# A change to a kernel

A Trainium2 kernel in raw Bass. Each change is traced through the code before it is run; then its result is given, and at the end why.

## The inputs

From the reference program:

~~~python
kernel_name = 'mk_decoder_postln_d2_seqx_r4_3867a3'
~~~

The reference program's inputs, by name, type and shape:

~~~text
x: float32 [4, 512, 512]
ctx_512: float32 [4, 512, 128]
L0_attn_Wq: float32 [512, 512]
L0_attn_bq: float32 [512]
L0_attn_Wk: float32 [512, 512]
L0_attn_bk: float32 [512]
L0_attn_Wv: float32 [512, 512]
L0_attn_bv: float32 [512]
L0_attn_Wo: float32 [512, 512]
L0_attn_bo: float32 [512]
L0_ffn_w_gate: float32 [2048, 512]
L0_ffn_w_up: float32 [2048, 512]
L0_ffn_w_down: float32 [512, 2048]
L1_attn_Wq: float32 [512, 512]
L1_attn_bq: float32 [512]
L1_attn_Wk: float32 [512, 512]
L1_attn_bk: float32 [512]
L1_attn_Wv: float32 [512, 512]
L1_attn_bv: float32 [512]
L1_attn_Wo: float32 [512, 512]
L1_attn_bo: float32 [512]
L1_xattn_Wq: float32 [128, 128]
L1_xattn_Wk: float32 [128, 128]
L1_xattn_gamma_raw: float32 []
L1_ffn_router_w: float32 [16, 512]
L1_ffn_router_bias: float32 [16]
L1_ffn_Wu: float32 [16, 512, 256]
L1_ffn_Wg: float32 [16, 512, 256]
L1_ffn_Wd: float32 [16, 256, 512]
L1_ffn_Su: float32 [1, 512, 512]
L1_ffn_Sg: float32 [1, 512, 512]
L1_ffn_Sd: float32 [1, 512, 512]
~~~

## The kernel

This version passes the check below. Parts that the changes do not touch are left out, as marked.

~~~python
import concourse.bass as bass
from concourse import mybir
from contextlib import ExitStack
F32 = mybir.dt.float32
F32R = mybir.dt.float32r
BF16 = mybir.dt.bfloat16
U32 = mybir.dt.uint32
I32 = mybir.dt.int32
ALU = mybir.AluOpType
ACT = mybir.ActivationFunctionType
AX = mybir.AxisListType
P = 128
NB = 4
S = 512
D = 512
# ... lines 16 to 19 left out
MAGIC = 12582912.0
# ... lines 21 to 41 left out
def rstd_steps(nc, stats, mean, var, y, a):
    v = nc.vector
    even, odd = stats[:, :, 0:3], stats[:, :, 3:6]
    yield v.tensor_tensor(mean, even[:, :, 1], odd[:, :, 1], ALU.add)
    yield v.tensor_tensor(a, even[:, :, 1], odd[:, :, 1], ALU.subtract)
    yield v.tensor_tensor(var, even[:, :, 2], odd[:, :, 2], ALU.add)
    yield v.tensor_scalar(mean, mean, 0.5, None, ALU.mult)
    yield v.tensor_tensor(a, a, a, ALU.mult)
    yield v.tensor_scalar(var, var, 1.0 / D, LN_EPS, ALU.mult, ALU.add)
    yield v.scalar_tensor_tensor(out=var, in0=a, scalar=0.25, in1=var, op0=ALU.mult, op1=ALU.add)
    yield v.tensor_scalar(a.bitcast(I32), var.bitcast(I32), 1, None, ALU.logical_shift_right)
    yield v.tensor_scalar(y.bitcast(I32), a.bitcast(I32), -1.0, 1597463007.0, ALU.mult, ALU.add)
    for _ in range(4):
        yield v.tensor_tensor(a, y, y, ALU.mult)
        yield v.tensor_tensor(a, a, var, ALU.mult)
        yield v.tensor_scalar(a, a, -0.5, 1.5, ALU.mult, ALU.add)
# ... lines 58 to 65 left out
def emit_layernorm(nc, step, z, out, t):
    for inst in moment_steps(nc, t, z):
        step(inst)
    for i in range(NT):
        step(nc.vector.tensor_scalar(out[:, i, :], z[:, i, :], t["mean"][:, i:i + 1], t["rstd"][:, i:i + 1],
                                     ALU.subtract, ALU.mult))
# ... lines 72 to 76 left out
def stage_self_attention(nc, tag, X, C, wts, bias_qk, bias_rows, x_src=None):
# ... lines 78 to 83 left out
    pe, ve, ac, gp = nc.tensor, nc.vector, nc.scalar, nc.gpsimd
    ctx = ExitStack()
    with ctx:
# ... lines 87 to 198 left out
        def _(pool):
# ... lines 200 to 204 left out
            def apply_norm(b):
                pool.wait_ge(residual, NT * (b + 1))
                pool.wait_ge(moments, MOMENTS * (b + 1))
                for i in range(NT):
                    gp.tensor_scalar(X[:, b, i, :], X[:, b, i, :], ln["mean"][:, i:i + 1], ln["rstd"][:, i:i + 1],
                                     ALU.subtract, ALU.mult).then_inc(applied, 1)
            stack(pool, 0, (1, 3))
            stack(pool, 1, (1, 3))
            for n in range(GROUPS):
# ... lines 214 to 216 left out
                if g == 1:
                    pool.wait_ge(m_free, drained("v", (b, 1, 1)))
                    for i in range(NT):
                        gp.tensor_tensor(X[:, b, i, :], X[:, b, i, :], BR[:, 1, :], ALU.add).then_inc(residual, 1)
# ... lines 221 to 272 left out
        def _(dve):
# ... lines 274 to 285 left out
            for x in plan:
                if x[0] == "W":
                    w = x[1]
                    dve.wait_ge(w_hi, w + 1)
                    ve.tensor_tensor(WL[:, w].rearrange("p k n -> p (k n)"),
                                     WS[w % 2].rearrange("p k n -> p (k n)"),
                                     WH[:, w].bitcast(F32).rearrange("p k n -> p (k n)"),
                                     ALU.subtract).then_inc(w_lo, 1)
                elif x[0] == "M":
# ... lines 295 to 301 left out
                    if kind == "xt":
                        dve.wait_ge(hi_done, hi_at[arg] + 1)
                        ks = slice(2 * arg[1], 2 * arg[1] + 2)
                        last = ve.tensor_tensor(XTL[:, ks, :].rearrange("p k s -> p (k s)"), m[:],
                                                XTH[:, ks, :].bitcast(F32).rearrange("p k s -> p (k s)"),
                                                ALU.subtract)
                    elif kind == "v":
# ... lines 309 to 312 left out
                        last = ve.tensor_tensor(V[:, 2 * pair:2 * pair + 2, cols],
                                                m[:, 0:BANK].rearrange("p (i d) -> p i d", i=2),
                                                BR[:, 0:1, cols].to_broadcast([P, 2, D // 2]), ALU.add)
                    elif kind == "qk":
                        c = arg % G
                        dve.wait_ge(qk_hi, 2 * arg + 1)
                        ve.scalar_tensor_tensor(out=HL[:, 0, :], in0=m[:, 0:BANK], scalar=BQK[:, 0, c:c + 1],
                                                in1=HL[:, 1, :].bitcast(F32), op0=ALU.add, op1=ALU.subtract)
                        dve.wait_ge(qk_hi, 2 * arg + 2)
                        last = ve.scalar_tensor_tensor(out=HL[:, 3, :], in0=m[:, BANK:], scalar=BQK[:, 1, c:c + 1],
                                                       in1=HL[:, 2, :].bitcast(F32), op0=ALU.add, op1=ALU.subtract)
# ... lines 324 to 335 left out
                    elif kind == "out":
# ... lines 337 to 339 left out
                        last = ve.tensor_tensor(x_rows, m[:], x_rows, ALU.add)
# ... lines 341 to 351 left out
                elif x[0] == "R":
                    n = x[1]
                    dve.wait_ge(at_hi, n + 1)
                    ve.tensor_tensor(ATL[:, n % G, :], AQ[:], ATH[:, n % G, :].bitcast(F32),
                                     ALU.subtract).then_inc(at_lo, 1)
# ... lines 357 to 363 left out
            for i in range(NT):
                step(ve.tensor_scalar(X[:, b, i, :], X[:, b, i, :], ln["mean"][:, i:i + 1], ln["rstd"][:, i:i + 1],
                                      ALU.subtract, ALU.mult))
# ... lines 367 to 477 left out
def stage_cross_attention(nc, X, C, A):
# ... lines 479 to 487 left out
    pe, ve, ac, gp = nc.tensor, nc.vector, nc.scalar, nc.gpsimd
    ctx = ExitStack()
    with ctx:
# ... lines 491 to 617 left out
        def _(pool):
# ... lines 619 to 625 left out
            for b in range(NB - 1):
                pool.wait_ge(m_free, drained("turn", KV * b + KV - 1))
                gp.tensor_tensor(Z[b % 2][:], Z[b % 2][:], X[:, b, :, :], ALU.add).then_inc(added, 1)
                pool.wait_ge(moments, MOMENTS * (b + 1))
                for i in range(NT):
                    gp.tensor_scalar(X[:, b, i, :], Z[b % 2][:, i, :], ln["mean"][:, i:i + 1], ln["rstd"][:, i:i + 1],
                                     ALU.subtract, ALU.mult).then_inc(applied, 1)
# ... lines 633 to 670 left out
        def _(dve):
            dve.wait_ge(ctx_hi, 1)
            ve.tensor_tensor(CL[:].rearrange("p b s -> p (b s)"), CT[:].rearrange("p b s -> p (b s)"),
                             CH[:].bitcast(F32).rearrange("p b s -> p (b s)"), ALU.subtract).then_inc(ctx_lo, 1)
# ... lines 675 to 688 left out
            for n, x in enumerate(m_units):
# ... lines 690 to 692 left out
                if kind == "xt":
# ... lines 694 to 698 left out
                    ve.tensor_tensor(XTL[:, ks, :].rearrange("p k s -> p (k s)"), m[:],
                                     XTH[:, ks, :].bitcast(F32).rearrange("p k s -> p (k s)"),
                                     ALU.subtract).then_inc(m_free, 1)
# ... lines 702 to 730 left out
            step(ve.tensor_tensor(z[:], z[:], X[:, b, :, :], ALU.add))
            for _ in pending:
                pass
            for i in range(NT):
                step(ve.tensor_scalar(X[:, b, i, :], z[:, i, :], ln["mean"][:, i:i + 1], ln["rstd"][:, i:i + 1],
                                      ALU.subtract, ALU.mult))
# ... lines 737 to 789 left out
                    for h in range(4):
                        last = pe.matmul(O[VW * h:VW * (h + 1), :], V[:, (g // KV) % 2, j, g % KV, :],
                                         PT[:, j, h, :], start=(j == 0), stop=(j == NT - 1))
                    last.then_inc(pv_full, 1)
def stage_ffn(nc, X, C, A):
    F = 2048
    FC = F // P
    NTILE = NB * NT
    QB, EPS = 128.0, 1e-5
    CW = F ** -0.5
    pe, ve, ac, gp = nc.tensor, nc.vector, nc.scalar, nc.gpsimd
    ctx = ExitStack()
    with ctx:
        sb = lambda n, s, d: ctx.enter_context(nc.sbuf_tensor(f"ffn_{n}", s, d))
        ps = lambda n, w: ctx.enter_context(nc.psum_tensor(f"ffn_{n}", [P, w], F32))
        sem = own_semaphores(nc, ctx, f"ffn")
        XF = X[:].rearrange("p b i d -> p (b i) d")
        WG = sb("WG", [P, KC, F], BF16)
        WU = sb("WU", [P, KC, F], BF16)
        WD = sb("WD", [P, FC, D], BF16)
        HM = sb("HM", [P, 2, 2 * P], F32R)
        XQF = sb("XQF", [P, D], F32)
        XQ = sb("XQ", [P, D], BF16)
        XQT = sb("XQT", [P, KC, P], BF16)
        SG = sb("SG", [P, 2, BANK], F32)
        YQ = sb("YQ", [P, F], BF16)
        YQT = sb("YQT", [P, FC, P], BF16)
        small = lambda n, w: sb(n, [P, w], F32)
        xscale, gscale, uscale = small("xscale", NTILE), small("gscale", NTILE), small("uscale", NTILE)
        xmax = small("xmax", NTILE)
        wsum, wmean, thr, nthr = small("wsum", 3), small("wmean", 3), small("thr", 3), small("nthr", 3)
        ymax, yinv, yscale, deq = small("ymax", 1), small("yinv", 1), small("yscale", 1), small("deq", 1)
        magic = small("magic", 1)
        ones = sb("ones", [P, P], F32)
        stats = sb("stats", [P, NTILE, 6], F32)
        mean, var, rstd, tmp = (small(n, NTILE) for n in ("mean", "var", "rstd", "tmp"))
        RAW = [sb(f"RAW{i}", [P, 8192], F32) for i in range(2)]
        INT = RAW[1][:, 0:F]
        Y4 = RAW[1][:, F:2 * F]
        Y = RAW[1][:, 2 * F:3 * F]
        S13 = RAW[1][:, 3 * F:3 * F + 1024]
        Y2 = RAW[0][:, 0:F]
        SIGN = RAW[1][:, 0:2 * BANK].rearrange("p (c n) -> p c n", c=2)
        ITH = sb("ITH", [P, FC, P], F32R)
        ITL = sb("ITL", [P, FC, P], F32R)
        GU = ps("GU", 2 * BANK)
        TT = ps("TT", 2 * BANK)
        R = [ps(f"R{i}", 2 * BANK) for i in range(2)]
        w_in, w_abs, w_sum, w_mean, w_cut, w_made = (sem(n) for n in ("w_in", "w_abs", "w_sum", "w_mean", "w_cut", "w_made"))
        w_in2 = sem("w_in2")
        between = sem("between")
        sign_in, sign_made, ones_set = sem("sign_in"), sem("sign_made"), sem("ones_set")
        prep = sem("prep")
        xq_done, gu_full, gu_free = sem("xq_done"), sem("gu_full"), sem("gu_free")
        silu_done = sem("silu_done")
        th_full, th_hi, th_free = sem("th_full"), sem("th_hi"), sem("th_free")
        h_full, h_copied, bf_done = sem("h_full"), sem("h_copied"), sem("bf_done")
        quant, rounded, yq_done = sem("quant"), sem("rounded"), sem("yq_done")
        yt_full, yt_free = sem("yt_full"), sem("yt_free")
        z_done, stat, norm = sem("z_done"), sem("stat"), sem("norm")
        xq1, xt_full, d_full = sem("xq1"), sem("xt_full"), sem("d_full")
        wpart = small("wpart", 12)
        QSTEPS, PREP = 9, NTILE + 3 + 15 + 2
        before_gu = lambda s: 1 + 5 * s
        HEAD, TAIL = (-1, 0, 1), (15, 16, 17)
        HALVES = (slice(0, F // 2), slice(F // 2, F))
        has = lambda s, lo, hi: not isinstance(s, int) or lo <= s <= hi
        block = ctx.enter_context(nc.Block())
        @block.sync
        def _(sp):
            srcs = [A["w_gateT"].rearrange("(k p) n -> p k n", p=P), A["w_upT"].rearrange("(k p) n -> p k n", p=P),
                    A["w_downT"].rearrange("(c p) n -> p c n", p=P)]
            for w in range(3):
                if w == 2:
                    sp.wait_ge(w_made, 1)
                dst = RAW[w % 2][:].rearrange("p (k n) -> p k n", k=srcs[w].shape[1])
                sp.dma_start(dst, srcs[w]).then_inc((w_in, w_in2, w_in)[w], 16)
            sp.wait_ge(w_made, 2)
            sp.dma_start(SIGN, A["signs"].rearrange("p (c n) -> p c n", c=4)[:, 0:2, :]).then_inc(sign_in, 16)
        @block.gpsimd
# ... lines 870 to 875 stand in the diff
                act.wait_ge((w_in, w_in2, w_in)[w], (16, 16, 32)[w])
                for q in range(4):
                    dst = WD[:].rearrange("p c n -> p (c n)")[:, F * q:F * (q + 1)]
                    if w or q:
                        act.wait_ge(w_abs, 4 * w + q)
                    ac.activation(dst, RAW[w % 2][:, F * q:F * (q + 1)], ACT.Abs,
                                  accum_out=wpart[:, 4 * w + q:4 * w + q + 1]).then_inc(w_abs, 1)
            act.wait_ge(sign_in, 16)
            ac.activation(HM[:], SIGN[:, :, 0:2 * P], ACT.Copy).then_inc(sign_made, 1)
            act.wait_ge(ones_set, 2)
            act.wait_ge(prep, PREP)
            def step(s):
                if has(s, 1, 16):
                    t = s - 1
                    act.wait_ge(th_full, 2 * t + 1)
                    ac.activation(ITH[:, 0:8, :].rearrange("p c n -> p (c n)"), TT[:], ACT.Identity).then_inc(th_hi, 1)
                if has(s, 2, 17):
                    t = s - 2
                    act.wait_ge(h_full, 2 * t + 2)
                    act.wait_ge(bf_done, t)
                    ac.activation(S13[:, 0:BANK], R[0][:, BANK:], ACT.Identity)
                    ac.activation(S13[:, BANK:], R[1][:, BANK:], ACT.Identity).then_inc(h_copied, 1)
                for u in range(4):
                    if has(s, 0, 15):
                        act.wait_ge(gu_full, 4 * s + u + 1)
                        act.sem_inc(between, 1)
                        ac.activation(SG[:, u % 2, :], GU[:, 0:BANK], ACT.Silu,
                                      scale=gscale[:, bass.ds(s, 1)]).then_inc(silu_done, 1)
                    if u == 0 and has(s, 1, 16):
                        t = s - 1
                        act.wait_ge(th_full, 2 * t + 2)
                        ac.activation(ITH[:, 8:16, :].rearrange("p c n -> p (c n)"), TT[:], ACT.Identity).then_inc(th_hi, 1)
                if has(s, 2, 17):
                    t = s - 2
                    act.wait_ge(quant, QSTEPS * (t + 1))
                    for half in HALVES:
                        ac.activation(Y[:, half], Y[:, half], ACT.Identity, scale=yscale[:, 0:1],
                                      bias=magic[:, 0:1]).then_inc(rounded, 1)
                    for v, half in enumerate(HALVES):
                        act.wait_ge(yt_full, 2 * t + v + 1)
                        ac.activation(YQT[:].rearrange("p c n -> p (c n)")[:, half], TT[:].bitcast(BF16)[:, half],
                                      ACT.Copy).then_inc(yt_free, 1)
            for s in HEAD:
                step(s)
            with act.Fori(2, 15) as s:
                step(s)
            for s in TAIL:
                step(s)
        @block.vector
        def _(dve):
            pre = Steps(dve, prep, 0, PREP)
            for t in range(NTILE):
                pre(ve.tensor_reduce(xmax[:, t:t + 1], XF[:, t, :], AX.X, ALU.max, apply_absolute_value=True))
            pre(ve.tensor_scalar(xmax[:], xmax[:], EPS, None, ALU.max))
            pre(ve.reciprocal(xscale[:], xmax[:]))
            pre(ve.tensor_scalar(xscale[:], xscale[:], QB, None, ALU.mult))
            for w, (dst, kn) in enumerate(((WG, KC), (WU, KC), (WD, FC))):
                dve.wait_ge(w_abs, 4 * (w + 1))
                pre(ve.reduce_sum(wsum[:, w:w + 1], wpart[:, 4 * w:4 * w + 4], AX.X))
                dve.wait_ge(w_sum, w + 1)
                pre(ve.tensor_scalar(wmean[:, w:w + 1], R[0][:, w:w + 1], 1.0 / (D * F), EPS, ALU.mult, ALU.max))
                pre(ve.tensor_scalar(thr[:, w:w + 1], wmean[:, w:w + 1], 0.5, None, ALU.mult))
                pre(ve.tensor_scalar(nthr[:, w:w + 1], wmean[:, w:w + 1], -0.5, None, ALU.mult))
                flat = dst[:].rearrange("p k n -> p (k n)")
                pre(ve.tensor_scalar(flat, RAW[w % 2][:], thr[:, w:w + 1], None, ALU.is_gt))
                ve.scalar_tensor_tensor(out=flat, in0=RAW[w % 2][:], scalar=nthr[:, w:w + 1], in1=flat,
                                        op0=ALU.is_lt, op1=ALU.subtract).then_inc(w_made, 1)
                dve.wait_ge(w_made, w + 1)
            for w, dst in enumerate((gscale, uscale)):
# ... lines 945 to 955 stand in the diff
                    dve.wait_ge(th_hi, 2 * t + v + 1)
                    cs = slice(8 * v, 8 * v + 8)
                    ve.tensor_tensor(ITL[:, cs, :].rearrange("p c n -> p (c n)"), TT[:],
                                     ITH[:, cs, :].bitcast(F32).rearrange("p c n -> p (c n)"),
                                     ALU.subtract).then_inc(th_free, 1)
                def gate_up(u):
                    dve.wait_ge(silu_done, 4 * s + u + 1)
                    if not isinstance(s, int) or s >= 1:
                        dve.wait_ge(th_full, 2 * (s - 1) + (1 if u < 2 else 2))
                    ve.scalar_tensor_tensor(out=INT[:, BANK * u:BANK * (u + 1)], in0=GU[:, BANK:],
                                            scalar=uscale[:, bass.ds(s, 1)], in1=SG[:, u % 2, :],
                                            op0=ALU.mult, op1=ALU.mult).then_inc(gu_free, 1)
                def butterfly():
                    t = s - 2
                    dve.wait_ge(h_copied, t + 1)
                    for i in range(2):
                        for j, op in enumerate((ALU.add, ALU.subtract)):
                            last = ve.tensor_tensor(Y4[:, BANK * (2 * i + j):BANK * (2 * i + j + 1)], R[i][:, 0:BANK],
                                                    S13[:, BANK * i:BANK * (i + 1)], op)
                    last.then_inc(bf_done, 1)
                    dve.wait_ge(bf_done, t + 1)
                if has(s, 2, 17):
                    q = Steps(dve, quant, s - 2, QSTEPS)
                if has(s, 1, 16):
                    lower(0)
                if has(s, 0, 15):
                    gate_up(0)
                if has(s, 2, 17):
                    butterfly()
                if has(s, 1, 16):
                    lower(1)
                if has(s, 0, 15):
                    gate_up(1)
                if has(s, 2, 17):
                    dve.wait_ge(yq_done, 2 * s - 4)
                    q(ve.tensor_tensor(Y2[:, 0:1024], Y4[:, 0:1024], Y4[:, 1024:], ALU.add))
                    q(ve.tensor_tensor(Y2[:, 1024:], Y4[:, 0:1024], Y4[:, 1024:], ALU.subtract))
                if has(s, 0, 15):
                    gate_up(2)
                if has(s, 2, 17):
                    pairs = lambda y, n: y.rearrange("p (g r n) -> p g r n", r=2, n=2 * P)[:, :, n, :]
                    q(ve.tensor_tensor(pairs(Y, 0), pairs(Y2, 0), pairs(Y2, 1), ALU.add))
                    q(ve.tensor_tensor(pairs(Y, 1), pairs(Y2, 0), pairs(Y2, 1), ALU.subtract))
                    q(ve.tensor_reduce(ymax[:], Y, AX.X, ALU.max, apply_absolute_value=True))
                    q(ve.tensor_scalar(ymax[:], ymax[:], CW, EPS, ALU.mult, ALU.max))
                    q(ve.reciprocal(yinv[:], ymax[:]))
# ... lines 1002 to 1011 stand in the diff
                    dve.wait_ge(yt_full, 2 * s - 4)
                    for v, half in enumerate(HALVES):
                        dve.wait_ge(rounded, 2 * s - 3 + v)
                        ve.tensor_scalar(YQ[:, half], Y[:, half], MAGIC, QB - 1, ALU.subtract, ALU.min).then_inc(yq_done, 1)
                if isinstance(s, int) and s >= 16:
                    n = before_gu(16) + (s - 16)
                elif isinstance(s, int) and s == -1:
                    n = 0
                else:
                    n = before_gu(s) + 4
                if has(s, -1, 14):
                    dve.wait_ge(xt_full, s + 2)
                    inst = ve.tensor_copy(XQT[:].rearrange("p k n -> p (k n)"), GU[:, BANK:BANK + 256].bitcast(BF16))
                    if not has(s, 2, 17):
                        inst.then_inc(gu_free, 1)
                if has(s, 2, 17):
                    t = s - 2
                    dve.wait_ge(d_full, t + 1)
                    ve.scalar_tensor_tensor(out=XF[:, t, :], in0=GU[:, 0:BANK], scalar=deq[:, 0:1],
                                            in1=XF[:, t, :], op0=ALU.mult, op1=ALU.add).then_inc(gu_free, 1)
                    dve.wait_ge(gu_free, n + 1)
                    ve.bn_stats(stats[:, t, :], XF[:, t, :]).then_inc(stat, 1)
            for s in HEAD:
                step(s)
            with dve.Fori(2, 15) as s:
                step(s)
            for s in TAIL:
                step(s)
            dve.wait_ge(stat, NTILE)
            fin = Steps(dve, norm, 0, RSTD_STEPS + NTILE)
            emit_rstd(nc, fin, stats[:], mean[:], var[:], rstd[:], tmp[:])
            for t in range(NTILE):
                fin(ve.tensor_scalar(XF[:, t, :], XF[:, t, :], mean[:, t:t + 1], rstd[:, t:t + 1],
                                     ALU.subtract, ALU.mult))
            fin.done()
        @block.tensor
        def _(t_):
            eng = t_
            eng.wait_ge(ones_set, 2)
            for w in range(3):
                eng.wait_ge(prep, NTILE + 3 + 5 * w + 1)
                pe.matmul(R[0][:, w:w + 1], ones[:], wsum[:, w:w + 1], start=True, stop=True).then_inc(w_sum, 1)
            eng.wait_ge(prep, PREP)
            eng.wait_ge(sign_made, 1)
            def turn_half(s, v):
                t = s - 1
                if v == 0:
                    if not isinstance(s, int) or s > 1:
                        eng.wait_ge(yt_free, 2 * t - 2)
                    eng.wait_ge(gu_free, before_gu(t) + 4)
                else:
                    eng.wait_ge(th_free, 2 * t + 1)
                for c in range(8):
                    f = P * (8 * v + c)
                    last = pe.transpose(TT[:, P * c:P * (c + 1)], INT[:, f:f + P], C["ident"][:])
                last.then_inc(th_full, 1)
            def gate_up(s, u):
                eng.wait_ge(gu_free, before_gu(s) + u)
                for w, W in enumerate((WG, WU)):
                    for k in range(KC):
                        last = pe.matmul(GU[:, BANK * w:BANK * (w + 1)], XQT[:, k, :], W[:, k, BANK * u:BANK * (u + 1)],
                                         start=(k == 0), stop=(k == KC - 1))
                last.then_inc(gu_full, 1)
            def transform(s, v):
                t = s - 1
                if v == 0:
                    eng.wait_ge(bf_done, t)
                eng.wait_ge(th_free, 2 * t + v + 1)
                for g in range(4):
                    n = 0
                    for c in range(2):
                        for part in (ITH, ITL):
                            last = pe.matmul(R[v][:, 2 * P * g:2 * P * (g + 1)], part[:, 2 * (4 * v + g) + c, :],
                                             HM[:, c, :], start=(n == 0), stop=(n == 3))
                            n += 1
                last.then_inc(h_full, 1)
            def step(s):
                if has(s, 1, 16):
                    turn_half(s, 0)
                if has(s, 0, 15):
# ... lines 1092 to 1104 left out
                if has(s, -1, 14):
                    eng.wait_ge(gu_free, 0 if isinstance(s, int) and s == -1 else before_gu(s) + 4)
                    eng.wait_ge(xq_done, s + 2)
                    for k in range(KC):
                        last = pe.transpose(GU[:, BANK:BANK + 256].bitcast(BF16)[:, P * k:P * (k + 1)],
                                            XQ[:, P * k:P * (k + 1)], C["identb"][:])
                    last.then_inc(xt_full, 1)
                if has(s, 2, 17):
                    t = s - 2
                    eng.wait_ge(th_free, 2 * NTILE if isinstance(s, int) and s == 17 else 2 * s)
# ... lines 1115 to 1120 left out
                    if isinstance(s, int) and s >= 15:
# ... lines 1122 to 1133 left out
def stage_graph(nc, X, C, A):
    E, TOPK, HALVINGS = 128, 153, 25
    NTILE = NB * NT
    DVE_TILES = 8
    SCALE = 1.0 / (32 ** 0.5 * 4)
    pe, ve, ac, gp = nc.tensor, nc.vector, nc.scalar, nc.gpsimd
    ctx = ExitStack()
    with ctx:
# ... lines 1142 to 1144 left out
        XF = X[:].rearrange("p b i d -> p (b i) d")
# ... lines 1146 to 1198 left out
        def _(act):
            act.wait_ge(q["loaded"], 48)
            ac.activation(gamma[:], graw[:], ACT.Sigmoid).then_inc(q["gam"], 1)
            with act.Fori(0, NB) as b:
# ... lines 1203 to 1205 left out
                for v in range(2):
                    act.wait_ge(q["sim_full"], b * 2 + v + 1)
                    act.sem_inc(q["between"], 1)
                    ac.activation(SIM[:, bass.ds(b * NT + 2 * v, 2), :].rearrange("p i s -> p (i s)"), PP[1 + v][:],
# ... lines 1210 to 1217 left out
            with act.Fori(0, NB) as b:
# ... lines 1219 to 1224 left out
                for i in range(NT):
                    ac.activation(XS[:, i, :], XF[:, b * NT + i, :], ACT.Identity, scale=g2[:, 0:1]).then_inc(q["xs"], 1)
        @block.vector
        def _(dve):
            dve.wait_ge(q["gam"], 1)
            pre = Steps(dve, q["gam2"], 0, 2)
            pre(ve.tensor_scalar(g2[:], gamma[:], -1.0, 2.0, ALU.mult, ALU.add))
            pre(ve.tensor_scalar(gh[:], gamma[:], 0.5, None, ALU.mult))
            with dve.Fori(0, NB) as b:
                r = Steps(dve, q["ranged"], b, 4)
                for v in range(2):
                    dve.wait_ge(q["sim_taken"], b * 2 + v + 1)
                    sim = SIM[:, bass.ds(b * NT + 2 * v, 2), :]
                    r(ve.tensor_reduce(low[:, bass.ds(b * NT + 2 * v, 2)], sim, AX.X, ALU.min))
                    r(ve.tensor_reduce(width[:, bass.ds(b * NT + 2 * v, 2)], sim, AX.X, ALU.max))
            first = Steps(dve, q["spread"], 0, 2)
            first(ve.tensor_tensor(width[:], width[:], low[:], ALU.subtract))
            first(ve.tensor_scalar(width[:], width[:], 0.5, None, ALU.mult))
            with dve.Fori(0, HALVINGS) as n:
                k = Steps(dve, q["halved"], n, 4)
                ve.tensor_tensor(mid[:], low[:], width[:], ALU.add).then_inc(q["mid_done"], 1)
                dve.wait_ge(q["mid_done"], n + 1)
                for t in range(DVE_TILES):
                    inst = ve.tensor_scalar(seen_v[:, t, :], SIM[:, t, :], mid[:, t:t + 1], 0.0, ALU.is_ge, ALU.add,
# ... lines 1249 to 1257 left out
                k(ve.tensor_tensor(low[:], low[:], take[:], ALU.add))
                k(ve.tensor_scalar(width[:], width[:], 0.5, None, ALU.mult))
                k.done()
            with dve.Fori(0, NB) as b:
                dve.wait_ge(q["turned"], b * 2)
                for i in range(NT):
                    dve.wait_ge(q["sigm"], b * NT + i + 1)
                    ve.scalar_tensor_tensor(out=L[:, i, :], in0=SIM[:, b * NT + i, :], scalar=low[:, bass.ds(b * NT + i, 1)],
                                            in1=SIGM[:, i, :], op0=ALU.is_ge, op1=ALU.mult).then_inc(q["masked"], 1)
                for v in range(2):
# ... lines 1268 to 1271 left out
                    ve.tensor_tensor(SUM[:, 2 * v:2 * v + 2, :].rearrange("p i s -> p (i s)"), PP[2 * v][:],
                                     L[:, 2 * v:2 * v + 2, :].rearrange("p i s -> p (i s)"), ALU.add).then_inc(q["summed"], 1)
                    dve.wait_ge(q["summed"], b * 2 + v + 1)
                    for j in range(2):
                        i = 2 * v + j
                        dve.wait_ge(q["xs"], b * NT + i + 1)
                        ve.scalar_tensor_tensor(out=XF[:, b * NT + i, :], in0=SUM[:, i, :], scalar=gh[:, 0:1],
                                                in1=XS[:, i, :], op0=ALU.mult, op1=ALU.add).then_inc(q["z_done"], 1)
                        dve.wait_ge(q["z_done"], b * NT + i + 1)
                        ve.bn_stats(stats[:, b * NT + i, :], XF[:, b * NT + i, :]).then_inc(q["stat"], 1)
# ... lines 1282 to 1284 left out
            for t in range(NTILE):
                fin(ve.tensor_scalar(XF[:, t, :], XF[:, t, :], mean[:, t:t + 1], rstd[:, t:t + 1],
                                     ALU.subtract, ALU.mult))
            fin.done()
def stage_experts(nc, X, C, A):
    NE, F, NTILE = 16, 256, NB * NT
# ... lines 1291 to 1307 left out
def route_and_share(nc, X, C, A, T, NE, F, SLOT_TILES):
    NTILE = NB * NT
    pe, ve, ac, gp = nc.tensor, nc.vector, nc.scalar, nc.gpsimd
    ctx = ExitStack()
    with ctx:
# ... lines 1313 to 1315 left out
        XF = X[:].rearrange("p b i d -> p (b i) d")
# ... lines 1317 to 1355 left out
        q = {n: sem(n) for n in ("router_in router_hi router_lo xt_full xt_hi xt_lo logits routed ex_done made "
# ... lines 1357 to 1363 left out
        def _(sp):
# ... lines 1365 to 1368 left out
            sp.dma_start(T["x_rows"].rearrange("(t p) d -> p t d", p=P), XF).then_inc(q["copied"], 16)
# ... lines 1370 to 1376 left out
        def _(pool):
# ... lines 1378 to 1391 left out
            for t in range(NTILE):
                for k in range(2):
                    pool.indirect_dma_start(out=T["table"], out_offset=bass.IndirectOffsetOnAxis(place[:, k, t:t + 1], 0),
# ... lines 1395 to 1397 left out
        def _(act):
# ... lines 1399 to 1401 left out
            for n in range(2 * NB):
                b, kk = n // 2, n % 2
                act.wait_ge(q["xt_full"], n + 1)
# ... lines 1405 to 1409 left out
            with act.Fori(0, 2) as j:
                act.wait_ge(q["y_full"], j * (4 * NB) + DONE0)
                act.sem_inc(q["between"], 1)
                ac.activation(WH[:], RAW[:, bass.ds(j, 1), :].rearrange("p o w -> p (o w)"), ACT.Copy).then_inc(q["w_hi"], 1)
# ... lines 1414 to 1421 left out
        def _(dve):
            dve.wait_ge(q["router_hi"], 1)
            ve.tensor_tensor(RWL[:], RW[:], RWH[:].bitcast(F32), ALU.subtract).then_inc(q["router_lo"], 1)
            for n in range(2 * NB):
# ... lines 1426 to 1428 left out
                ve.tensor_tensor(XTL[:, 2 * kk:2 * kk + 2, cs], UG[n % 2][:].rearrange("p (k s) -> p k s", k=2),
                                 XTH[:, 2 * kk:2 * kk + 2, cs].bitcast(F32), ALU.subtract).then_inc(q["xt_lo"], 1)
# ... lines 1431 to 1434 left out
            route(ve.tensor_tensor(LB[:], wide3(Y[0]), RB[:], ALU.add))
            route(ve.tensor_copy(LG[:], wide3(Y[0])))
            route(ve.tensor_reduce(lmax[:, :, 0], LG[:], AX.X, ALU.max))
            route(ve.tensor_tensor(EX[:], LG[:], spread(lmax[:]), ALU.subtract))
# ... lines 1439 to 1446 left out
            for k, one in enumerate((ONE0, ONE1)):
                route(ve.tensor_tensor(PICK[:], EX[:], one[:], ALU.mult))
                route(ve.tensor_reduce(T["share"][:, k, :], PICK[:], AX.X, ALU.add))
            route(ve.tensor_tensor(MASK[:], ONE0[:], ONE1[:], ALU.add))
            assert route.n == SORTED
            route(ve.tensor_tensor(total[:], T["share"][:, 0, :], T["share"][:, 1, :], ALU.add))
# ... lines 1453 to 1457 left out
            for t in range(NTILE):
                route(ve.tensor_tensor(BEFORE[:, t + 1, :], BEFORE[:, t, :], wide3(Y[1][:, BANK:])[:, t, :], ALU.add))
            route(ve.tensor_scalar(tiles_i[:], BEFORE[:, NTILE, :], P - 1.0, None, ALU.add))
            route(ve.tensor_scalar(tiles_i[:], tiles_i[:], 7, None, ALU.arith_shift_right))
            route(ve.tensor_copy(tiles_f[:], tiles_i[:]))
            for e in range(NE):
                route(ve.tensor_tensor(first[:, 0, e + 1:e + 2], first[:, 0, e:e + 1], tiles_f[:, e:e + 1], ALU.add))
            route(ve.tensor_tensor(SLOTS[:], BEFORE[:, 0:NTILE, :], wide3(Y[1]), ALU.add))
            route(ve.scalar_tensor_tensor(out=SLOTS[:], in0=first[:, :, 0:NE].to_broadcast([P, NTILE, NE]),
                                          scalar=float(P), in1=SLOTS[:], op0=ALU.mult, op1=ALU.add))
            for k, one in enumerate((ONE0, ONE1)):
                route(ve.tensor_tensor(PICK[:], SLOTS[:], one[:], ALU.mult))
                route(ve.tensor_reduce(slot_f[:, k, :], PICK[:], AX.X, ALU.add))
# ... lines 1471 to 1473 left out
            route(ve.scalar_tensor_tensor(out=place[:], in0=in_tile[:], scalar=float(SLOT_TILES), in1=place_tile[:],
                                          op0=ALU.mult, op1=ALU.add))
            route(ve.memset(expert_f[:], 0.0))
            for e in range(1, NE):
                route(ve.scalar_tensor_tensor(out=expert_f[:], in0=tile_no[:], scalar=first[:, 0, e:e + 1],
                                              in1=expert_f[:], op0=ALU.is_ge, op1=ALU.add))
            route(ve.tensor_scalar(expert_f[:], expert_f[:], float(P), row[:, 0:1], ALU.mult, ALU.add))
# ... lines 1481 to 1485 left out
            def gather(j, m):
                for i in range(NT):
                    dve.wait_ge(q["y_full"], j * (4 * NB) + 4 * m + i + 1 + DONE0)
                    ve.tensor_tensor(XF[:, m * NT + i, :], Y[i // 2][:, BANK * (i % 2):BANK * (i % 2 + 1)],
                                     XF[:, m * NT + i, :], ALU.add).then_inc(q["y_free"], 1)
            dve.wait_ge(q["copied"], 16)
            with dve.Fori(0, 2) as j:
                dve.wait_ge(q["w_hi"], j + 1)
                ve.tensor_tensor(WL[:], RAW[:, bass.ds(j, 1), :].rearrange("p o w -> p (o w)"), WH[:].bitcast(F32),
                                 ALU.subtract).then_inc(q["w_lo"], 1)
                for m in range(NB):
# ... lines 1497 to 1501 left out
                    for h in range(2):
                        u = 2 * m + h
                        dve.wait_ge(q["h_hi"], j * (2 * NB) + u + 1)
                        ve.tensor_tensor(HL[:, m % 2, h, :], H[:, h, :], HH[:, m % 2, h, :].bitcast(F32),
                                         ALU.subtract).then_inc(q["h_lo"], 1)
# ... lines 1507 to 1510 left out
        def _(t_):
            for n in range(2 * NB):
# ... lines 1513 to 1515 left out
                for k in range(2):
                    for i in range(NT):
                        f = P * (2 * kk + k)
                        last = pe.transpose(UG[n % 2][:, BANK * k + P * i:BANK * k + P * (i + 1)],
                                            XF[:, b * NT + i, f:f + P], C["ident"][:])
                last.then_inc(q["xt_full"], 1)
# ... lines 1522 to 1569 left out
def run_slots(nc, X, C, A, T, F, SLOT_TILES):
# ... lines 1571 to 1573 left out
    pe, ve, ac, gp = nc.tensor, nc.vector, nc.scalar, nc.gpsimd
    ctx = ExitStack()
    with ctx:
# ... lines 1577 to 1598 left out
        q = {n: sem(n) for n in ("picked xt_full x_hi x_lo up_hi down_hi up_lo up_lo_pool down_lo "
# ... lines 1600 to 1613 left out
        def has(t, lo, hi):
            return not isinstance(t, int) or lo <= t <= hi
        @block.gpsimd
        def _(pool):
            def fetch(t, i):
                i = i % RING
                pool.indirect_dma_start(out=XG[i], out_offset=None, in_=T["x_rows"],
                                        in_offset=bass.IndirectOffsetOnAxis(PICK[i][:, 0:1], 0)).then_inc(x_in[i], 16)
                pool.indirect_dma_start(out=RAW[i], out_offset=None, in_=weights,
                                        in_offset=bass.IndirectOffsetOnAxis(PICK[i][:, 1:2], 0)).then_inc(w_in[i], 16)
            def rest(t, i):
                pool.wait_ge(q["up_hi"], 2 * t + 2)
                gp.tensor_tensor(WL[i % 2][:, PARTS[1]], RAW[i % RING][:, PARTS[1]],
                                 WH[i % 2][:, PARTS[1]].bitcast(F32), ALU.subtract).then_inc(q["up_lo_pool"], 1)
# ... lines 1628 to 1631 left out
            def step(t, i):
                if has(t, 0, SLOT_TILES - RING):
                    pool.wait_ge(q["picked"], t + RING)
                    if has(t, 1, SLOT_TILES):
                        if not isinstance(t, int):
                            pool.sem_inc(q["between"], 1)
                        pool.wait_ge(q["down_lo"], t)
                        if not isinstance(t, int):
                            pool.sem_inc(q["between"], 1)
                        pool.wait_ge(q["up_lo_pool"], t)
                    if not isinstance(t, int):
# ... lines 1643 to 1648 left out
        def _(sp):
            def step(t, i):
                if has(t, 1, SLOT_TILES):
                    sp.wait_ge(q["y_taken"], t)
                    if not isinstance(t, int):
                        sp.sem_inc(q["between"], 1)
                    n = (i - 1) % RING
                    rows = slice(P * (t - 1), P * t) if isinstance(t, int) else bass.ds((t - 1) * P, P)
# ... lines 1657 to 1661 left out
        def _(act):
            def turned(t, i):
                act.wait_ge(q["xt_full"], t + 1)
# ... lines 1665 to 1673 left out
            def step(t, i):
                turn = t // RING if isinstance(t, int) else None
# ... lines 1676 to 1699 left out
        def _(dve):
            def pick(t, i):
                col = slice(t, t + 1) if isinstance(t, int) else bass.ds(t, 1)
# ... lines 1703 to 1705 left out
            def turned_rest(t, i):
                dve.wait_ge(q["x_hi"], t + 1)
                ve.tensor_tensor(XTL[i % 2], XT[:], XTH[i % 2].bitcast(F32), ALU.subtract).then_inc(q["x_lo"], 1)
            def up_rest(t, i):
                dve.wait_ge(q["up_hi"], 2 * t + 1)
                ve.tensor_tensor(WL[i % 2][:, PARTS[0]], RAW[i % RING][:, PARTS[0]],
                                 WH[i % 2][:, PARTS[0]].bitcast(F32), ALU.subtract).then_inc(q["up_lo"], 1)
# ... lines 1713 to 1716 left out
            def step(t, i):
# ... lines 1718 to 1721 left out
                if has(t, 1, SLOT_TILES):
                    dve.wait_ge(q["h_hi"], t)
                    ve.tensor_tensor(HL[:], HT[:, 0:F], HH[:].bitcast(F32), ALU.subtract).then_inc(q["h_lo"], 1)
# ... lines 1725 to 1729 left out
                if has(t, 1, SLOT_TILES):
                    n = (i - 1) % RING
                    dve.wait_ge(q["y_full"], t)
                    if has(t, RING + 1, SLOT_TILES):
                        if isinstance(t, int):
# ... lines 1735 to 1738 left out
                if has(t, 0, SLOT_TILES - 1):
                    dve.wait_ge(q["down_hi"], t + 1)
                    ve.tensor_tensor(WL[i % 2][:, DOWN], RAW[i][:, DOWN], WH[i % 2][:, DOWN].bitcast(F32),
                                     ALU.subtract).then_inc(q["down_lo"], 1)
            run(dve, step)
        @block.tensor
        def _(t_):
            def turn_tokens(t, i, count):
# ... lines 1747 to 1751 left out
                last.then_inc(q["xt_full"], 1)
            turn_tokens(0, 0, 16)
            def step(t, i):
# ... lines 1755 to 1778 left out
                if has(t, 0, SLOT_TILES - 2):
                    if isinstance(t, int):
# ... lines 1781 to 1797 left out
def combine_slots(nc, X, T):
    NTILE, RING = NB * NT, 4
    ve = nc.vector
    ctx = ExitStack()
    with ctx:
        sb = lambda n, s, d: ctx.enter_context(nc.sbuf_tensor(f"combine_{n}", s, d))
        sem = own_semaphores(nc, ctx, f"combine")
        XF = X[:].rearrange("p b i d -> p (b i) d")
# ... lines 1806 to 1812 left out
        def _(pool):
            for t in range(NTILE):
                if t >= RING:
                    pool.wait_ge(added, 2 * (t - RING) + 2)
                for k in range(2):
                    pool.indirect_dma_start(out=YG[t % RING][:, k, :], out_offset=None, in_=T["y_rows"],
                                            in_offset=bass.IndirectOffsetOnAxis(T["slot"][:, k, t:t + 1], 0)
                                            ).then_inc(y_in[t % RING], 16)
        @block.vector
        def _(dve):
            for t in range(NTILE):
                dve.wait_ge(y_in[t % RING], 32 * (t // RING + 1))
                for k in range(2):
                    ve.scalar_tensor_tensor(out=XF[:, t, :], in0=YG[t % RING][:, k, :], scalar=T["share"][:, k, t:t + 1],
                                            in1=XF[:, t, :], op0=ALU.mult, op1=ALU.add).then_inc(added, 1)
                    dve.wait_ge(added, 2 * t + k + 1)
                ve.bn_stats(stats[:, t, :], XF[:, t, :]).then_inc(stat, 1)
# ... lines 1830 to 1832 left out
            for t in range(NTILE):
                fin(ve.tensor_scalar(XF[:, t, :], XF[:, t, :], mean[:, t:t + 1], rstd[:, t:t + 1],
                                     ALU.subtract, ALU.mult))
# ... lines 1836 to 1871 left out
def build(nc, A, out, stages="ABFCEM"):
    ctx = ExitStack()
    with ctx:
        X = ctx.enter_context(nc.sbuf_tensor("X", [P, NB, NT, D], F32))
# ... lines 1876 to 1933 left out
~~~

## The check

Each version is built for the chip and then run in the instruction-level simulator with its race detector on. The run must end, and the outputs must be finite and agree with the reference within bounds. A version can fail by a data race, a semaphore race, a deadlock, NaN or inf, wrong values, a read of memory that it has not written, or a refusal by the build. The simulator fills memory that was never written with NaN and refuses most reads of bytes that still belong to an earlier tile.

## Change 1, to the kernel above

~~~diff
--- before.py
+++ after.py
@@ -870,6 +870,14 @@
         def _(pool):
             pool.memset(ones[:], 1.0).then_inc(ones_set, 1)
             pool.memset(magic[:], MAGIC).then_inc(ones_set, 1)
+            pool.wait_ge(prep, PREP)
+            for t in range(NTILE):
+                pool.wait_ge(xq_done, t)
+                gp.tensor_scalar(XQF[:], XF[:, t, :], xscale[:, t:t + 1], MAGIC, ALU.mult, ALU.add).then_inc(xq1, 1)
+                pool.wait_ge(xq1, t + 1)
+                if t:
+                    pool.wait_ge(xt_full, t)
+                gp.tensor_scalar(XQ[:], XQF[:], MAGIC, QB - 1, ALU.subtract, ALU.min).then_inc(xq_done, 1)
         @block.scalar
         def _(act):
             for w in range(3):
@@ -945,11 +953,6 @@
                 pre(ve.tensor_scalar(dst[:], xmax[:], wmean[:, w:w + 1], -1.0 / QB, ALU.mult, ALU.mult))
             pre.done()
             dve.wait_ge(sign_made, 1)
-            def quantise_x(t):
-                dve.wait_ge(xq_done, t)
-                ve.tensor_scalar(XQF[:], XF[:, t, :], xscale[:, bass.ds(t, 1)], MAGIC, ALU.mult, ALU.add).then_inc(xq1, 1)
-                dve.wait_ge(xq1, t + 1)
-                ve.tensor_scalar(XQ[:], XQF[:], MAGIC, QB - 1, ALU.subtract, ALU.min).then_inc(xq_done, 1)
             def step(s):
                 def lower(v):
                     t = s - 1
@@ -1002,10 +1005,6 @@
                     q(ve.tensor_scalar(yscale[:], yinv[:], QB * CW, None, ALU.mult))
                     q(ve.tensor_scalar(deq[:], ymax[:], wmean[:, 2:3], -1.0 / QB, ALU.mult, ALU.mult))
                     q.done()
-                if has(s, -1, 14):
-                    if not isinstance(s, int) or s >= 0:
-                        dve.wait_ge(xt_full, s + 1)
-                    quantise_x(s + 1)
                 if has(s, 0, 15):
                     gate_up(3)
                 if has(s, 2, 17):
~~~

### Trace

1. The diff, hunk by hunk.
   - Hunk 1 (gpsimd): after the two memsets, a wait on `prep`, then a static loop t = 0..15 (NTILE = NB * NT = 16). It reads `XF[:, t, :]` and `xscale`, writes `XQF` and `XQ`, waits on `xq_done`, `xq1`, `xt_full`, and increments `xq1` and `xq_done`.
   - Hunk 2 (vector): `quantise_x` is deleted, and with it the waits on `xq_done` and `xq1` and both increments.
   - Hunk 3 (vector `step`): the call for s in -1..14 is deleted, with its wait `xt_full, s + 1`. `gate_up(3)` now follows `q.done()`.

2. Operand legality of the two new instructions. `XF` is a view of `X`, an SBUF tensor. `xscale`, `XQF` and `XQ` come from `sb`, so they are SBUF too. The Trainium skill's PSUM page bars GpSimd from PSUM, and no operand is there. The first op uses one [P,1] fp32 pointer scalar and one immediate with mult/add. The second uses two immediates with subtract/min and writes bf16. `gp.tensor_scalar` already runs in this kernel on fp32 SBUF with [P,1] scalars. `gp` is bound at the top of `stage_ffn`. Shapes are [128,512] on both sides. Rounding still happens by storing fp32 `XQF` after adding MAGIC = 1.5 * 2^23 and subtracting it in a second instruction, so the arithmetic is the same sequence.

3. Is `xscale` final when the pool reads it? The vector engine writes it in `reciprocal` and then in `tensor_scalar(xscale, xscale, QB, ...)`, both steps of `pre` on `prep`. PREP = 16 + 3 + 15 + 2 = 36. The printed steps are 16 reduces, 3 scalings, five per weight, and two for `gscale`/`uscale`. The pool's `wait_ge(prep, PREP)` needs all 36, so the read is after the write. `XF` was produced by an earlier stage, and inside this stage its first writer is the residual at s = 2. Step 5 takes that up.

4. First trips on the pool.
   - t = 0: `xq_done >= 0` passes. XQF is written and xq1 = 1. The wait for 1 orders the XQF read. There is no `xt_full` wait, because nobody has read XQ yet. XQ is written and xq_done = 1.
   - t = 1: `xq_done >= 1` means the read of XQF at t = 0 has finished, so XQF may be overwritten; xq1 = 2. `xt_full >= 1` comes from PE step s = -1, whose last transpose of XQ(0) carries the increment. XQ is then overwritten and xq_done = 2.
   - t = 8: waits xq_done 8, xq1 9, xt_full 8.
   - t = 15: waits xq_done 15, xq1 16, xt_full 15; it leaves xq_done = 16.
   
   The GPSIMD warning in the Trainium skill that consecutive Pool instructions do not synchronise the cores is met, since each dependence has a completion-semaphore wait. `xt_full` sits on the last of four transposes, and the TensorE page says matmuls complete in program order, so all four reads of XQ are covered.

5. Can a pool read of `XF[:, t, :]` overlap the vector write of the same tile? The write is `scalar_tensor_tensor(out=XF[:, t, :], ...)` at s = t + 2. For tile 0 that is s = 2. The vector engine waited `xt_full, s + 2` at s = -1, that is 1, before `XQT` was copied. PE reached xt_full = 1 only after `wait_ge(xq_done, 1)`, and the pool raised xq_done to 1 after xq1 = 1, the completion of the XF read. For tile 13 the vector engine writes at s = 15, after passing `xt_full >= 14` at s = 12. For tile 15 it writes at s = 17, after `xt_full >= 16` at s = 14. The pool may be reading tile t + 2 or so while tile t is written, but those are disjoint columns of X. The final normalisation comes later still. This closes on the XQT wait.

6. Does PE still see the right XQ? PE at s waits `xq_done, s + 2` before transposing tile s + 1. At s = -1 that is 1, at s = 7 it is 9, at s = 14 it is 16. The pool cannot overwrite tile s + 1 with s + 2 before xt_full = s + 2, which is PE's own increment for tile s + 1. Both directions are closed.

7. Did PE's wait on `xq_done` carry an ordering that only the vector engine supplied? Formerly it also implied that the vector chain up to `q.done()` had run. Just before it PE waits `gu_free, before_gu(s) + 4`. For s = 2 that is 11 + 4 = 15, reached by `gate_up(3)` of that step, which stands after `q.done()` in the vector stream, both before and after the change. So the transpose into `GU[:, BANK:BANK + 256]` still starts after `gate_up(3)` has read that bank. At s = -1 the value is 0 and no gate/up matmul precedes. PSUM bank order rests on `gu_free`, not on `xq_done`.

8. The removed vector wait `xt_full, s + 1`: does something else in the step rely on it? It protected XQ, which the vector engine no longer writes. The XQT copy has its own `xt_full, s + 2`. The next gate/up on PE waits `before_gu(s + 1)`, whose increment comes from the copy for early s. In the steady loop the copy has no increment of its own and the residual op after it carries `gu_free`; those lines are unchanged, with the same neighbours. No ordering is lost here.

9. Neighbours of the removed call. `gate_up(3)` now comes directly after `q.done()`. It waits `silu_done, 4 * s + 4`, then `th_full`, and runs one instruction with `uscale[:, bass.ds(s, 1)]`. The nine `q` operations remain nine, matching QSTEPS = 9. `gate_up(3)` writes `INT` columns 1536..2047 and reads GU and SG, none of which the `q` chain writes: Y2 is in RAW[0], and Y and Y4 are other thirds of RAW[1]. Might the waits stack up in a new way inside `Fori`? The old code had `q.done()`, two register-valued waits, then an instruction with a `bass.ds` operand, the same form. The body of `Steps` is left out and need not be guessed at.

10. Is there a deadlock? Pool t needs xt_full t, from PE step s = t - 2, which needs xq_done t, the pool's previous trip. At the start the pool needs only `prep`; PE's `w_sum` matmuls need `ones_set = 2`, which the pool signals before it blocks on `prep`. So the memsets precede the wait, and preparation can finish. The vector engine has lost waits and gained none. The XQT wait at s = -1 needs xq_done 1 from the pool, available after prep. PE's remaining order in lines 1092 to 1104 is left out but unchanged, and its quantised input is now available no later in the dependency graph.

11. Semaphore ownership. `xq1` and `xq_done` each have one incrementing engine, now the pool. All 16 increments of each are followed by a waiter: the pool takes each xq1 value, PE takes each xq_done value to 16. Increments are serialised by those same waits, so no threshold can be met by two different increments.

12. Forecast. The riskiest new access is the pool's read of `XF[:, t, :]` beside the vector engine's in-place residual writes. It closes through `xq1`, `xq_done`, `xt_full` and the vector line `dve.wait_ge(xt_full, s + 2)`. XQ reuse closes on `pool.wait_ge(xt_full, t)`. No fault was found, and the numbers are unchanged, so the version is expected to pass. What doubt remains lies in the left-out helpers.

Verdict before the run: it passes the check (chance of passing: 93 in 100).

### Result

The version passed the check.

## Why change 1 passed

A near version failed with a data race:

~~~text
RaceCondition: Single-core race (core 0)
WRITE(ffn_XQF) without proper synchronization with prior op READ(ffn_XQF) which is Pool instruction #160, but this WRITE is only synchronized with Pool instructions through #159.
Prior Instruction I-10626 :  PL TensorScalarPtr wait:S[ffn_xq1]>=1 out=[dt.bfloat16@ffn_XQ_set:[[512, 128], [1, 512]]] in=[dt.float32@ffn_XQF_set:[[512, 128], [1, 512]], 12582912, 127] op0=AluOpType.subtract reverse0=False op1=AluOpType.min reverse1=False apply_transpose=False is_tensor_scalar_addr=False is_scalar_tensor_tensor=False is_tensor_tensor_scan=False negate_second_output=False  update:S[ffn_xq_done]++1
[cut]
~~~

From that version to this one:

~~~diff
--- before.py
+++ after.py
@@ -873,4 +873,5 @@
             pool.wait_ge(prep, PREP)
             for t in range(NTILE):
+                pool.wait_ge(xq_done, t)
                 gp.tensor_scalar(XQF[:], XF[:, t, :], xscale[:, t:t + 1], MAGIC, ALU.mult, ALU.add).then_inc(xq1, 1)
                 pool.wait_ge(xq1, t + 1)
~~~

The easiest place to break was reuse of the single `XQF` buffer by the new pool loop. Each trip writes it with the first `gp.tensor_scalar` and reads it with the second. `pool.wait_ge(xq1, t + 1)` orders that read after the write. `pool.wait_ge(xq_done, t)` orders the next trip's write after the read, because `xq_done` is the increment of the reading instruction.

The near version differs only by lacking that second wait. Its message names the pair: a WRITE of `ffn_XQF` against the prior READ, I-10626, which waits `S[ffn_xq1]>=1` and updates `ffn_xq_done`. The write was synchronized with Pool instructions only through #159, while the read is #160. So the later write knew of the earlier write but not of the read between them.

The rule that decides is the checker's, from the message: program order on the pool queue does not count as synchronization. The removed `quantise_x` held the same wait as `dve.wait_ge(xq_done, t)`, so the move kept it. The other new reuse is closed in code: `XQ` by `pool.wait_ge(xt_full, t)`. The near version on a chip: not run. Both instructions start at one partition, so the race need not do harm there.

The trace in hindsight. The forecast was right. Step 4 decided it: at t = 1 it closed the `XQF` overwrite on `xq_done >= 1`, the very wait the near version lacks. Two details are false. Step 5, "tile t + 2 or so": when tile t is written at s = t + 2, with s at most 14, the vector engine has already passed `xt_full` >= t + 4, so the pool can be reading only tile t + 4 or t + 5, or be done; still disjoint. Step 9, "other thirds of RAW[1]": `RAW[1]` is 8192 wide and F is 2048, so `Y4` and `Y` are quarters. Step 9 leaves `Steps` unseen, step 10 lines around PE's gate/up; the pass settles both doubts for the simulator.

To carry over. When a write-then-read pair through one buffer moves to the pool queue in a loop, check that the next trip's write is ordered after the read, by a wait that covers the read's completion (here a wait on the reader's own completion semaphore) or an explicit drain, not only that the read waits on the write.
